# A change to a kernel

A Trainium2 kernel in Tile for eight cores. Each change is traced through the code before it is run; then its result is given, and at the end why.

## The inputs

From the reference program:

~~~python
kernel_name = 'mk_conv_seq_d1_conv_nhwc512_08b3f2'
_drawn_inputs = setup_float32
def setup_float32(seed: int = 0):
    np.random.seed(seed)
    _w = jnp.asarray
    def _rec_inputs():
        import jax
        import jax.numpy as jnp
        _gk = jax.random.key(0)
        x = 7.22e-05 + 1 * jax.random.normal(jax.random.fold_in(_gk, 1), (16, 32, 32, 512), jnp.float32)
        return x
    x = _rec_inputs()
    def _L0_conv_setup():
        import jax, jax.numpy as jnp
        import numpy as np
        CH = 512
        HEADS = 8
        HEAD_CH = 64
        HIDDEN = HEADS * HEAD_CH
        GROUPS = 32
        EPS = 1e-05
        def group_norm(x, scale, offset):
            b, h, w, c = x.shape
            xg = x.reshape(b, h, w, GROUPS, c // GROUPS)
            mean = jnp.mean(xg, axis=(1, 2, 4), keepdims=True)
            var = jnp.var(xg, axis=(1, 2, 4), keepdims=True)
            xg = (xg - mean) * jax.lax.rsqrt(var + EPS)
            return xg.reshape(b, h, w, c) * scale + offset
        key = jax.random.key(0)
        ks = jax.random.split(key, 6)
        x = jax.random.normal(ks[0], (16, 32, 32, CH), dtype=jnp.float32)
        gn_scale = jnp.ones((CH,), dtype=jnp.float32)
        gn_offset = jnp.zeros((CH,), dtype=jnp.float32)
        w_qkv = jax.random.normal(ks[1], (CH, 3 * HIDDEN), dtype=jnp.float32) * 0.02
        w_out = jax.random.normal(ks[2], (HIDDEN, CH), dtype=jnp.float32) * 0.02
        b_out = jax.random.normal(ks[3], (CH,), dtype=jnp.float32) * 0.02
        return {'x': x, 'gn_scale': gn_scale, 'gn_offset': gn_offset, 'w_qkv': w_qkv, 'w_out': w_out, 'b_out': b_out}
    _L0_conv_all = _L0_conv_setup()
    _L0_conv_in = {k: v for k, v in _L0_conv_all.items() if k in ('gn_scale', 'gn_offset', 'w_qkv', 'w_out', 'b_out', )}
    del _L0_conv_all
    return {
        "x": x,
        "L0_conv_gn_scale": _L0_conv_in["gn_scale"],
        "L0_conv_gn_offset": _L0_conv_in["gn_offset"],
        "L0_conv_w_qkv": _L0_conv_in["w_qkv"],
        "L0_conv_w_out": _L0_conv_in["w_out"],
        "L0_conv_b_out": _L0_conv_in["b_out"],
    }
def setup_float32(seed=0):
    import zlib
    import numpy as np
    out = dict(_drawn_inputs(seed))
    spreads = {'L0_conv_gn_scale': (1.0, 0.6), 'L0_conv_gn_offset': (0.0, 0.742)}
    factors = {'L0_conv_b_out': 3.014}
    for name, (base, spread) in spreads.items():
        noise = np.random.default_rng([zlib.crc32(name.encode()), seed]).standard_normal(out[name].shape)
        drawn = base * np.exp(spread * noise) if base else spread * noise
        out[name] = jnp.asarray(drawn.astype(out[name].dtype))
    for name, factor in factors.items():
        out[name] = (out[name] * factor).astype(out[name].dtype)
    return out
def setup_inputs():
    return {k: jnp.asarray(v).astype(jnp.bfloat16) for k, v in setup_float32(0).items()}
~~~

## The kernel

This version passes the check below.

~~~python
import contextlib
import numpy as np
import ml_dtypes
import concourse.bass as bass
import concourse.tile as tile
import concourse.replica_groups as rg
from concourse import mybir
from concourse.libnrt import PhysicalAddress
BF = mybir.dt.bfloat16
F32 = mybir.dt.float32
AF = mybir.ActivationFunctionType
ALU = mybir.AluOpType
ENG = mybir.EngineType
AX = mybir.AxisListType
I32 = mybir.dt.int32
EPS = 1e-5
LIMIT = 1e15
def input_shard_spec():
    return {"x": (("core_a", "core_b", "hbm"), None, None, None)}
def kernel(tc, ins, outs):
    nc = tc.nc
    x = ins["x"].rearrange("b h w c -> (b h w) c")
    out = outs[0].rearrange("b h w c -> (b h w) c")
    wqkv = ins["L0_conv_w_qkv"]
    wout = ins["L0_conv_w_out"]
    ident_d = nc.inline_tensor(np.eye(128).astype(ml_dtypes.bfloat16), name="ident_d")
    grp = np.kron(np.eye(8), np.ones((16, 16))) / 16.0
    grp_d = nc.inline_tensor(grp.astype(np.float32), name="grp_d")
    sends = [(0, 2), (2, 4), (4, 6), (6, 8), (8, 10), (10, 12), (12, 14), (14, 15), (15, 16)]
    ND = len(sends)
    n_sb = 2
    recv = [nc.dram_tensor(f"recv{i}", [8, (b - a) * 128, 512], BF) for i, (a, b) in enumerate(sends[:-n_sb])]
    units = [(0, p, 512 * h + 256 * b, 256) for h in range(2) for p in range(4) for b in range(2)]
    units += [(1, p, 256 * b, 256) for p in range(4) for b in range(2)]
    units += [(1, p, i0, L) for (i0, L) in ((512, 256), (768, 128), (896, 128)) for p in range(4)]
    NU = len(units)
    with contextlib.ExitStack() as es:
        sp = es.enter_context(tc.sbuf_pool(name="sp", bufs=1))
        pp = es.enter_context(tc.sbuf_pool(name="pp", bufs=8))
        wk = es.enter_context(tc.sbuf_pool(name="wk", bufs=2))
        at = es.enter_context(tc.sbuf_pool(name="at", bufs=4))
        ident = sp.tile([128, 128], BF, name="ident")
        grpm = sp.tile([128, 128], F32, name="grpm")
        onef = sp.tile([128, 1], F32, name="onef")
        warm = sp.tile([128, 512], BF, name="warm")
        nhalf = sp.tile([128, 4], F32, name="nhalf")
        xn = [sp.tile([128, 8, 512], BF, name=f"xn{i}") for i in range(2)]
        xT = [sp.tile([128, 4, 1024], BF, name=f"xT{i}") for i in range(2)]
        w = sp.tile([128, 4, 1536], BF, name="w")
        wo = sp.tile([128, 4, 512], BF, name="wo")
        bb = sp.tile([128, 512], BF, name="bb")
        gsc = sp.tile([128, 2, 4], BF, name="gsc")
        QT = [[sp.tile([128, 1024], BF, name=f"QT{i}{p}") for p in range(4)] for i in range(2)]
        KT = [[sp.tile([128, 1024], BF, name=f"KT{i}{p}") for p in range(4)] for i in range(2)]
        V = [[sp.tile([128, 8, 65], BF, name=f"V{i}{t}") for t in range(8)] for i in range(2)]
        A = [[sp.tile([128, 2, 512], BF, name=f"A{i}{b}") for b in range(4)] for i in range(2)]
        ot = [sp.tile([128, b - a, 512], BF, name=f"ot{i}") for i, (a, b) in enumerate(sends)]
        recv += [sp.tile([128, 8, 512], BF, name=f"rsb{i}") for i in range(n_sb)]
        rall = sp.tile([128, NU, 4], F32, name="rall")
        mine = sp.tile([128, 2], F32, name="mine")
        every = sp.tile([128, 8, 2], F32, name="every")
        good = sp.tile([128, 16], F32, name="good")
        gsum = sp.tile([128, 1], F32, name="gsum")
        bad = sp.tile([1, 1], I32, name="bad")
        nc.scalar.dma_start(out=ident[:], in_=ident_d[:])
        for im, a, b in ((0, 0, 2), (0, 2, 4), (0, 4, 8), (1, 0, 4), (1, 4, 8)):
            nc.sync.dma_start(
                out=xn[im][:, a:b, :],
                in_=x[im * 1024 + a * 128:im * 1024 + b * 128, :].rearrange("(t p) c -> p t c", p=128))
        nc.scalar.preload_act_table_set("silu_and_others")
        with nc.allow_non_contiguous_dma("norm parameters"):
            nc.scalar.dma_start(out=gsc[:, 0, :], in_=ins["L0_conv_gn_scale"].rearrange("(k p) -> p k", p=128))
            nc.scalar.dma_start(out=gsc[:, 1, :], in_=ins["L0_conv_gn_offset"].rearrange("(k p) -> p k", p=128))
        nc.scalar.dma_start(out=grpm[:], in_=grp_d[:])
        nc.sync.dma_start(out=w[:], in_=wqkv.rearrange("(k p) d -> p k d", p=128))
        nc.sync.dma_start(out=bb[:], in_=ins["L0_conv_b_out"][:].partition_broadcast(128))
        nc.sync.dma_start(out=wo[:], in_=wout.rearrange("(k p) d -> p k d", p=128))
        def mm_full(o, l, r, first, last):
            nc.tensor.matmul(o, l, r, start=first, stop=last)
        pB = tc.psum_pool(name="pB", bufs=1)
        pb = pB.__enter__()
        xps = {}
        nst = [sp.tile([128, 4, 2, 6], F32, name=f"st{im}") for im in range(2)]
        nac = [sp.tile([128, 2, 2, 2], F32, name=f"nac{im}") for im in range(2)]
        nab = [sp.tile([128, 2, 4], F32, name=f"ab{im}") for im in range(2)]
        act_k = (2, 2)
        def norm_transpose(im, h, kp, bank):
            s = pb.tile([128, 2, 512], BF, tag=f"b{bank}", name=f"xps{im}{h}{kp}")
            xps[(im, h, kp)] = s
            for t in range(4):
                for k in range(2):
                    nc.tensor.transpose(s[:, k, t * 128:(t + 1) * 128],
                                        xn[im][:, 4 * h + t, (2 * kp + k) * 128:(2 * kp + k + 1) * 128], ident[:])
            for k in range(2):
                c = 2 * kp + k
                if c < act_k[im]:
                    junk = wk.tile([128, 512], BF, tag="junk", name="junk")
                    nc.scalar.activation(junk[:], s[:, k, :], AF.Copy, scale=1.0 / 1024,
                                         accum_out=nac[im][:, h, c, 0:1])
                    junk = wk.tile([128, 512], BF, tag="junk", name="junk")
                    nc.scalar.activation(junk[:], s[:, k, :], AF.Square, scale=1.0 / 32,
                                         accum_out=nac[im][:, h, c, 1:2])
                else:
                    nc.vector.bn_stats(nst[im][:, c, h, :], s[:, k, :])
        mvt = [sp.tile([128, 4, 2], F32, name=f"mv{im}") for im in range(2)]
        tmpt = [sp.tile([128, 4], F32, name=f"tmp{im}") for im in range(2)]
        gst = [sp.tile([128, 4, 2], F32, name=f"gs{im}") for im in range(2)]
        rst = [sp.tile([128, 4], F32, name=f"rs{im}") for im in range(2)]
        def norm_stats(im):
            st, ab, mv, tmp, gs, rs = nst[im], nab[im], mvt[im], tmpt[im], gst[im], rst[im]
            a = act_k[im]
            for k in range(a, 4):
                nc.vector.bn_aggr(mv[:, k, :], st[:, k, :, :])
            nc.vector.tensor_mul(tmp[:, a:4], mv[:, a:4, 0], mv[:, a:4, 0])
            nc.vector.tensor_add(mv[:, 0:a, :], nac[im][:, 0, 0:a, :], nac[im][:, 1, 0:a, :])
            nc.vector.tensor_add(mv[:, a:4, 1], mv[:, a:4, 1], tmp[:, a:4])
            g = pb.tile([128, 8], F32, tag=("b4", "b2")[im], name=f"g{im}")
            nc.tensor.matmul(g[:], grpm[:], mv[:].rearrange("p k s -> p (k s)"), start=True, stop=True)
            nc.vector.tensor_copy(gs[:], g[:].rearrange("p (k s) -> p k s", s=2))
            nc.vector.tensor_mul(tmp[:], gs[:, :, 0], gs[:, :, 0])
            nc.vector.scalar_tensor_tensor(tmp[:], gs[:, :, 1], EPS, tmp[:], ALU.add, ALU.subtract)
            nc.vector.tensor_mul(mv[:, :, 0], gs[:, :, 0], gsc[:, 0, :])
            nc.gpsimd.tensor_tensor(rs[:], tmp[:], nhalf[:], ALU.pow)
        def norm_affine(im):
            ab, tmp, mv, rs = nab[im], tmpt[im], mvt[im], rst[im]
            nc.vector.tensor_mul(tmp[:], rs[:], mv[:, :, 0])
            nc.vector.tensor_mul(ab[:, 0, :], rs[:], gsc[:, 0, :])
            nc.vector.tensor_sub(ab[:, 1, :], gsc[:, 1, :], tmp[:])
        def norm_silu(im, h):
            ab = nab[im]
            for k in range(4):
                nc.scalar.activation(xT[im][:, k, h * 512:(h + 1) * 512], xps[(im, h, k // 2)][:, k % 2, :], AF.Silu,
                                     bias=ab[:, 1, k:k + 1], scale=ab[:, 0, k:k + 1])
        def dcopy(o, i):
            nc.vector.tensor_copy(o, i)
        def acopy(o, i):
            nc.scalar.activation(o, i, AF.Copy)
        def qk_task(im, which, p, h, copy=dcopy):
            dst = (QT if which == 0 else KT)[im][p][:, h * 512:(h + 1) * 512]
            c = which * 512 + p * 128
            return ([lambda ps, mm, k=k: mm(ps, w[:, k, c:c + 128], xT[im][:, k, h * 512:(h + 1) * 512], k == 0, k == 3)
                     for k in range(4)], lambda ps: copy(dst, ps))
        def v_task(im, t, copy=dcopy):
            return ([lambda ps, mm, k=k: mm(ps, xT[im][:, k, t * 128:(t + 1) * 128], w[:, k, 1024:1536], k == 0, k == 3)
                     for k in range(4)], lambda ps: copy(V[im][t][:, :, 0:64], ps.rearrange("p (h d) -> p h d", d=64)))
        aT = {}
        def prep_task(im, t, ps_=range(4)):
            def f(ps, mm):
                v = ps.bitcast(BF).rearrange("p (k q) -> p k q", q=128)
                for k in ps_:
                    nc.tensor.transpose(v[:, k, :], A[im][t // 2][:, t % 2, k * 128:(k + 1) * 128], ident[:])
            def e(ps):
                v = ps.bitcast(BF).rearrange("p (k q) -> p k q", q=128)
                if (im, t) not in aT:
                    aT[(im, t)] = at.tile([128, 4, 128], BF, tag="aT", name="aTt")
                nc.vector.tensor_copy(aT[(im, t)][:, ps_[0]:ps_[-1] + 1, :], v[:, ps_[0]:ps_[-1] + 1, :])
            return [f], e
        def o_task(im, t):
            g = im * 8 + t
            i = [a <= g < b for a, b in sends].index(True)
            return ([lambda ps, mm, p=p: mm(ps, aT[(im, t)][:, p, :], wo[:, p, :], p == 0, p == 3) for p in range(4)],
                    lambda ps: nc.vector.tensor_add(ot[i][:, g - sends[i][0], :], ps, xn[im][:, t, :]))
        def run(task, ps, mm):
            for f in task[0]:
                f(ps, mm)
            task[1](ps)
        chunks = [(u, c) for u in range(NU) for c in range(units[u][3] // 64)]
        steps = [chunks[i:i + 3] for i in range(0, len(chunks), 3)]
        NS = len(steps)
        step_of = {uc: g for g, s in enumerate(steps) for uc in s}
        Pt, av = {}, {}
        def emit_qk(g):
            for (u, c) in steps[g]:
                im, p, i0, L = units[u]
                s = pS.tile([128, 2, 512], F32, tag="S", name="s")
                n = 512 // L
                for jj in range(n):
                    j = n * c + jj
                    for e in range(2):
                        nc.tensor.matmul(s[:, e, jj * L:(jj + 1) * L],
                                         KT[im][p][64 * e:64 * e + 64, j * 128:(j + 1) * 128],
                                         QT[im][p][64 * e:64 * e + 64, i0:i0 + L], start=True, stop=True)
                pt = pp.tile([128, 2, 512], BF, tag="P", name="pt")
                nc.scalar.activation(pt[:], s[:], AF.Exp, scale=0.125)
                Pt[(u, c)] = pt
        def emit_av(u, c):
            im, p, i0, L = units[u]
            n, nq, t = 512 // L, L // 128, i0 // 128
            if c == 0:
                av[u] = pA.tile([128, 4, 65], F32, tag="av", name="avt")[:, 0:2 * nq, :].rearrange(
                    "p (q e) d -> p q e d", e=2)
            pt = Pt[(u, c)]
            for jj in range(n):
                j = n * c + jj
                for q in range(nq):
                    for e in range(2):
                        nc.tensor.matmul(av[u][:, q, e, :], pt[:, e, jj * L + q * 128:jj * L + (q + 1) * 128],
                                         V[im][j][:, 2 * p + e, :], start=(j == 0 and q == 0 and e == 0),
                                         stop=(j == 7 and q == nq - 1 and e == 1))
            if c == 8 // n - 1:
                r = rall[:, u, 0:2 * nq].rearrange("p (q e) -> p q e", e=2)
                nc.vector.reciprocal(r, av[u][:, :, :, 64])
                o = A[im][t // 2][:, t % 2:t % 2 + nq, p * 128:(p + 1) * 128].rearrange("p q (e d) -> p q e d", d=64)
                nc.vector.tensor_mul(o, av[u][:, :, :, 0:64], r.unsqueeze(3).to_broadcast([128, nq, 2, 64]))
        with tc.manual_schedule(engines={ENG.PE, ENG.Activation, ENG.DVE, ENG.Pool}):
            nc.gpsimd.memset(warm[:], 0.0)
            for im in range(2):
                for t in range(8):
                    nc.gpsimd.memset(V[im][t][:, :, 64:65], 1.0)
            nc.vector.memset(onef[:], 1.0)
            nc.vector.memset(nhalf[:], -0.5)
            nc.vector.memset(rall[:], 1.0)
            wt = pb.tile([128, 512], F32, tag="b7", name="wt")
            def heat(n):
                for _ in range(n):
                    nc.tensor.matmul(wt[:], warm[:, 0:128], warm[:], start=True, stop=True)
            for h in range(2):
                for kp in range(2):
                    norm_transpose(0, h, kp, 2 * h + kp)
            norm_transpose(1, 0, 0, 5)
            heat(5)
            norm_stats(0)
            norm_transpose(1, 1, 0, 6)
            heat(13)
            norm_affine(0)
            norm_silu(0, 0)
            norm_silu(0, 1)
            duo = [(qk_task(0, w_, 0, 0), pb.tile([128, 512], F32, tag=f"b{b}", name="bt")[:]) for w_, b in ((1, 7), (0, 4))]
            for k in range(4):
                for t, ps in duo:
                    t[0][k](ps, mm_full)
                if k == 1:
                    norm_transpose(1, 0, 1, 0)
            for t, ps in duo:
                t[1](ps)
            norm_transpose(1, 1, 1, 1)
            early = [v_task(0, t) for t in range(4)] + [qk_task(0, 1, 0, 1)] + [v_task(0, t) for t in range(4, 8)]
            early += [qk_task(0, 1, 1, 0), qk_task(0, 0, 1, 0), qk_task(0, 1, 1, 1)]
            for i, t in enumerate(early):
                run(t, pb.tile([128, 512], F32, tag=f"b{(7, 4, 3)[i % 3]}", name="bt")[:], mm_full)
                if i == 2:
                    norm_stats(1)
                if i == 4:
                    norm_affine(1)
                    norm_silu(1, 0)
                    norm_silu(1, 1)
                    nc.scalar.preload_act_table_set("natural_log_exp_and_others")
            for im in range(2):
                for t in range(8):
                    nc.gpsimd.tensor_add(xn[im][:, t, :], xn[im][:, t, :], bb[:])
            pB.__exit__(None, None, None)
            pS = es.enter_context(tc.psum_pool(name="pS", bufs=3, reuse_waits="tile"))
            pA = es.enter_context(tc.psum_pool(name="pA", bufs=1, reuse_waits="tile"))
            pM = es.enter_context(tc.psum_pool(name="pM", bufs=1, reuse_waits="tile"))
            def mtile():
                return pM.tile([128, 512], F32, tag="mm", name="mmt")[:]
            emit_qk(0)
            def first(im, p, i, c=0):
                u = next(k for k, v in enumerate(units) if v[0] == im and v[1] == p and v[2] <= i < v[2] + v[3])
                return step_of[(u, c)]
            tasks = []
            for p in range(4):
                if p > 1:
                    for h in range(2):
                        tasks.append((first(0, p, 0, 2 * h) - 3, 0, 4, qk_task(0, 1, p, h)))
                    tasks.append((first(0, p, 0) - 3, 0, 4, qk_task(0, 0, p, 0)))
                tasks.append((first(0, p, 512) - 3, 0, 4, qk_task(0, 0, p, 1)))
                for h in range(2):
                    tasks.append((first(1, p, 0, 2 * h) - 3, 0, 4, qk_task(1, 1, p, h)))
                tasks.append((first(1, p, 0) - 3, 0, 4, qk_task(1, 0, p, 0)))
                tasks.append((first(1, p, 512) - 3, 0, 4, qk_task(1, 0, p, 1)))
            for t in range(8):
                tasks.append((first(1, 0, 0, t // 2) - 2, 0, 4, v_task(1, t)))
            for im in range(2):
                for t in range(8 if im == 0 else 7):
                    u = max(k for k, v in enumerate(units) if v[0] == im and v[2] <= 128 * t < v[2] + v[3])
                    e = step_of[(u, units[u][3] // 64 - 1)] + 1
                    n = t % 2
                    tasks.append((e + n, e, 1, prep_task(im, t)))
                    tasks.append((e + 1 + n, e + 1, 4, o_task(im, t)))
            tasks.sort(key=lambda e: e[0])
            total = sum(t[2] for t in tasks)
            done = 0
            for g in range(NS - 1):
                emit_qk(g + 1)
                todo = []
                while len(todo) < 2 and tasks:
                    k = next((i for i, t in enumerate(tasks) if t[1] <= g), None)
                    if k is None:
                        break
                    urgent = any(sum(t[0] <= d for t in tasks) > 2 * (d - g) for d in range(g, min(g + 6, NS)))
                    if not (urgent or done + tasks[k][2] / 2 <= total * (g + 1) / (NS - 1)):
                        break
                    t = tasks.pop(k)
                    todo.append(t[3])
                    done += t[2]
                cut = [i for i in range(1, 3) if steps[g][i][1] == 0]
                at_ = ([cut[0], 3] if cut[0] == 1 else [0, cut[0]]) if cut else [0, 3]
                if len(todo) == 1:
                    at_ = cut[:1] or [3]
                for i in range(4):
                    if i in at_ and todo:
                        run(todo.pop(0), mtile(), mm_full)
                    if i < 3:
                        emit_av(*steps[g][i])
            for t in tasks:
                run(t[3], mtile(), mm_full)
            emit_av(*steps[NS - 1][0])
            run(prep_task(1, 7, range(3)), mtile(), mm_full)
            emit_av(*steps[NS - 1][1])
            s = pS.tile([128, 2, 512], F32, tag="S", name="so")[:, :, 0:256]
            def last(p):
                for b in range(2):
                    nc.tensor.matmul(s[:, b, :], aT[(1, 7)][:, p, :], wo[:, p, b * 256:(b + 1) * 256], start=(p == 0),
                                     stop=(p == 3))
            for p in range(3):
                last(p)
            nc.tensor.matmul(s[:, 1, :], ident[:], xn[1][:, 7, 256:512], start=False, stop=False)
            run(prep_task(1, 7, range(3, 4)), mtile(), mm_full)
            last(3)
            nc.scalar.activation(ot[ND - 1][:, 0, 256:512], s[:, 1, :], AF.Copy)
            nc.vector.tensor_add(ot[ND - 1][:, 0, 0:256], s[:, 0, :], xn[1][:, 7, 0:256])
            rf = rall[:].rearrange("p u c -> p (u c)")
            nc.vector.tensor_reduce(mine[:, 0:1], rf, AX.X, ALU.max)
            nc.vector.tensor_reduce(mine[:, 1:2], rf, AX.X, ALU.min)
        def gather(flags):
            with tc.collective(replica_groups=[list(range(8))],
                               shared_outs=[r[:] for r in recv] + ([every[:]] if flags else []), sems=ND + 1) as cc:
                for arm in tc.SwitchCoreId([ENG.Pool], n=256):
                    rank = arm.logical % 8
                    chip = [PhysicalAddress(arm.pa.node_id, arm.pa.rid, c) for c in range(8)]
                    (home,) = [q for q in chip if q.to_logical() % 8 == 0]
                    if rank:
                        mask = rg.get_dma_mask_from_physical(arm.pa.phys, home.phys)
                        for i in range(ND):
                            if i < ND - n_sb:
                                o, src = recv[i][rank].rearrange("(t p) c -> p t c", p=128), ot[i][:]
                            else:
                                o, src = recv[i][:, rank, :], ot[i][:, 0, :]
                            cc.remote_dma(o, src, remote_sem=cc.sems[i], pid=home.pnc, routing_id=home.rid,
                                          dma_engine_mask=mask)
                    else:
                        cc.wait_entry_barrier(synchronizes=[recv[0][:]])
                        tot = sum(bin(rg.get_dma_mask_from_physical(q.phys, home.phys)).count("1")
                                  for q in chip if q.phys != home.phys)
                        for i in range(ND):
                            cc.wait_inc(cc.sems[i], tot, acquire=[recv[i][:]])
                if flags:
                    cc.remote_dma_broadcast_einops(every[:], mine[:], remote_sem=cc.sems[ND],
                                                   repeat="R p f -> S p R f")
                    cc.wait_inc(cc.sems[ND], 16, acquire=[every[:]])
        ov = out.rearrange("(r q) c -> r q c", r=8)
        pid = nc.sync.partition_id()
        def store():
            with tc.If(pid == 0):
                for i, (a, b) in enumerate(sends):
                    nc.sync.dma_start(out=ov[0][a * 128:b * 128, :].rearrange("(t p) c -> p t c", p=128), in_=ot[i][:])
                    if i < ND - n_sb:
                        nc.sync.dma_start(out=ov[1:8, a * 128:b * 128, :], in_=recv[i][1:8])
                    else:
                        nc.sync.dma_start(out=ov[1:8, a * 128:b * 128, :].rearrange("r p c -> p r c"),
                                          in_=recv[i][:, 1:8, :])
        gather(True)
        store()
        bps = pM.tile([128, 512], F32, tag="mm", name="bps")[0:1, 0:1]
        nc.vector.tensor_scalar(good[:, 0:8], every[:, :, 0], LIMIT, None, op0=ALU.is_le)
        nc.vector.tensor_scalar(good[:, 8:16], every[:, :, 1], 1.0 / LIMIT, None, op0=ALU.is_ge)
        nc.vector.tensor_reduce(gsum[:], good[:], AX.X, ALU.add)
        nc.tensor.matmul(bps, gsum[:], onef[:], start=True, stop=True)
        nc.vector.tensor_scalar(bad[:], bps, -1.0, 2048.0, op0=ALU.mult, op1=ALU.add)
        rv = nc.values_load(bad[0:1, 0:1], min_val=0, max_val=2048)
        with tc.If(rv > 0):
            for im in range(2):
                for t in range(8):
                    tq = slice(t * 128, (t + 1) * 128)
                    for hd in range(8):
                        p, e = divmod(hd, 2)
                        hs = slice(64 * e, 64 * e + 64)
                        s = pS.tile([128, 2, 512], F32, tag="S", name="sg")
                        for b in range(2):
                            nc.tensor.matmul(s[:, b, :], QT[im][p][hs, tq], KT[im][p][hs, b * 512:(b + 1) * 512],
                                             start=True, stop=True)
                        m = wk.tile([128, 3], F32, tag="m", name="m")
                        nc.vector.tensor_reduce(m[:, 0:1], s[:].rearrange("p a b -> p (a b)"), AX.X, ALU.max)
                        nc.vector.tensor_scalar(m[:, 1:2], m[:, 0:1], -0.125, None, op0=ALU.mult)
                        P = pp.tile([128, 2, 512], BF, tag="P", name="pg")
                        nc.scalar.activation(P[:], s[:], AF.Exp, scale=0.125, bias=m[:, 1:2], accum_out=m[:, 2:3])
                        rc = wk.tile([128, 1], F32, tag="rc", name="rc")
                        nc.vector.reciprocal(rc[:], m[:, 2:3])
                        tp = pM.tile([128, 8, 128], BF, tag="mm", name="tp")
                        for j in range(8):
                            nc.tensor.transpose(tp[:, j, :], P[:, j // 4, (j % 4) * 128:(j % 4 + 1) * 128], ident[:])
                        PT = pp.tile([128, 8, 128], BF, tag="P", name="PT")
                        nc.vector.tensor_copy(PT[:], tp[:])
                        o = pA.tile([128, 512], F32, tag="av", name="og")[:, 0:64]
                        for j in range(8):
                            nc.tensor.matmul(o, PT[:, j, :], V[im][j][:, hd, 0:64], start=(j == 0),
                                             stop=(j == 7))
                        nc.vector.tensor_scalar(A[im][t // 2][:, t % 2, hd * 64:hd * 64 + 64], o, rc[:], None, op0=ALU.mult)
                    aT.pop((im, t))
                    run(prep_task(im, t), pM.tile([128, 512], F32, tag="mm", name="ta")[:], mm_full)
                    run(o_task(im, t), pM.tile([128, 512], F32, tag="mm", name="oo")[:], mm_full)
            gather(False)
            store()
~~~

## The check

Each version is built for the chip and then run in the instruction-level simulator with its race detector on. The run must end, and the outputs must be finite and agree with the reference within bounds. A version can fail by a data race, a semaphore race, a deadlock, NaN or inf, wrong values, a read of memory that it has not written, or a refusal by the build. The simulator fills memory that was never written with NaN and refuses most reads of bytes that still belong to an earlier tile. Tile gives a tile its slot at its first write; tiles of one tag take their slots in the order in which the code first writes them, while other ready work may be reordered; a deadlock over slots is found when the kernel is built.

## Change 1, to the kernel above

~~~diff
--- before.py
+++ after.py
@@ -84,24 +84,25 @@
         nac = [sp.tile([128, 2, 2, 2], F32, name=f"nac{im}") for im in range(2)]
         nab = [sp.tile([128, 2, 4], F32, name=f"ab{im}") for im in range(2)]
         act_k = (2, 2)
-        def norm_transpose(im, h, kp, bank):
-            s = pb.tile([128, 2, 512], BF, tag=f"b{bank}", name=f"xps{im}{h}{kp}")
-            xps[(im, h, kp)] = s
-            for t in range(4):
+        def norm_transpose(im, h, kp, bank, part=3):
+            if part & 1:
+                s = pb.tile([128, 2, 512], BF, tag=f"b{bank}", name=f"xps{im}{h}{kp}")
+                xps[(im, h, kp)] = s
+                for t in range(4):
+                    for k in range(2):
+                        nc.tensor.transpose(s[:, k, t * 128:(t + 1) * 128],
+                                            xn[im][:, 4 * h + t, (2 * kp + k) * 128:(2 * kp + k + 1) * 128], ident[:])
+            s = xps[(im, h, kp)]
+            if part & 2:
                 for k in range(2):
-                    nc.tensor.transpose(s[:, k, t * 128:(t + 1) * 128],
-                                        xn[im][:, 4 * h + t, (2 * kp + k) * 128:(2 * kp + k + 1) * 128], ident[:])
-            for k in range(2):
-                c = 2 * kp + k
-                if c < act_k[im]:
-                    junk = wk.tile([128, 512], BF, tag="junk", name="junk")
-                    nc.scalar.activation(junk[:], s[:, k, :], AF.Copy, scale=1.0 / 1024,
-                                         accum_out=nac[im][:, h, c, 0:1])
-                    junk = wk.tile([128, 512], BF, tag="junk", name="junk")
-                    nc.scalar.activation(junk[:], s[:, k, :], AF.Square, scale=1.0 / 32,
-                                         accum_out=nac[im][:, h, c, 1:2])
-                else:
-                    nc.vector.bn_stats(nst[im][:, c, h, :], s[:, k, :])
+                    c = 2 * kp + k
+                    if c < act_k[im]:
+                        for n, (f, sc) in enumerate(((AF.Copy, 1.0 / 1024), (AF.Square, 1.0 / 32))):
+                            junk = wk.tile([128, 512], BF, tag="junk", name="junk")
+                            nc.scalar.activation(junk[:], s[:, k, :], f, scale=sc,
+                                                 accum_out=nac[im][:, h, c, n:n + 1])
+                    else:
+                        nc.vector.bn_stats(nst[im][:, c, h, :], s[:, k, :])
         mvt = [sp.tile([128, 4, 2], F32, name=f"mv{im}") for im in range(2)]
         tmpt = [sp.tile([128, 4], F32, name=f"tmp{im}") for im in range(2)]
         gst = [sp.tile([128, 4, 2], F32, name=f"gs{im}") for im in range(2)]
@@ -114,6 +115,8 @@
             nc.vector.tensor_mul(tmp[:, a:4], mv[:, a:4, 0], mv[:, a:4, 0])
             nc.vector.tensor_add(mv[:, 0:a, :], nac[im][:, 0, 0:a, :], nac[im][:, 1, 0:a, :])
             nc.vector.tensor_add(mv[:, a:4, 1], mv[:, a:4, 1], tmp[:, a:4])
+        def norm_group(im):
+            mv, tmp, gs, rs = mvt[im], tmpt[im], gst[im], rst[im]
             g = pb.tile([128, 8], F32, tag=("b4", "b2")[im], name=f"g{im}")
             nc.tensor.matmul(g[:], grpm[:], mv[:].rearrange("p k s -> p (k s)"), start=True, stop=True)
             nc.vector.tensor_copy(gs[:], g[:].rearrange("p (k s) -> p k s", s=2))
@@ -187,8 +190,9 @@
             im, p, i0, L = units[u]
             n, nq, t = 512 // L, L // 128, i0 // 128
             if c == 0:
-                av[u] = pA.tile([128, 4, 65], F32, tag="av", name="avt")[:, 0:2 * nq, :].rearrange(
-                    "p (q e) d -> p q e d", e=2)
+                pool, tag = (pM, "mm") if L == 128 and p % 2 else (pA, "av")
+                av[u] = pool.tile([128, 512], F32, tag=tag, name="avt")[:, 0:130 * nq].rearrange(
+                    "p (q e d) -> p q e d", q=nq, e=2)
             pt = Pt[(u, c)]
             for jj in range(n):
                 j = n * c + jj
@@ -220,10 +224,12 @@
             norm_transpose(1, 0, 0, 5)
             heat(5)
             norm_stats(0)
-            norm_transpose(1, 1, 0, 6)
-            heat(13)
+            norm_group(0)
+            norm_transpose(1, 1, 0, 6, 1)
+            heat(10)
             norm_affine(0)
             norm_silu(0, 0)
+            norm_transpose(1, 1, 0, 6, 2)
             norm_silu(0, 1)
             duo = [(qk_task(0, w_, 0, 0), pb.tile([128, 512], F32, tag=f"b{b}", name="bt")[:]) for w_, b in ((1, 7), (0, 4))]
             for k in range(4):
@@ -234,13 +240,14 @@
             for t, ps in duo:
                 t[1](ps)
             norm_transpose(1, 1, 1, 1)
+            norm_stats(1)
             early = [v_task(0, t) for t in range(4)] + [qk_task(0, 1, 0, 1)] + [v_task(0, t) for t in range(4, 8)]
             early += [qk_task(0, 1, 1, 0), qk_task(0, 0, 1, 0), qk_task(0, 1, 1, 1)]
             for i, t in enumerate(early):
                 run(t, pb.tile([128, 512], F32, tag=f"b{(7, 4, 3)[i % 3]}", name="bt")[:], mm_full)
-                if i == 2:
-                    norm_stats(1)
-                if i == 4:
+                if i == 1:
+                    norm_group(1)
+                if i == 3:
                     norm_affine(1)
                     norm_silu(1, 0)
                     norm_silu(1, 1)
@@ -276,25 +283,32 @@
                     u = max(k for k, v in enumerate(units) if v[0] == im and v[2] <= 128 * t < v[2] + v[3])
                     e = step_of[(u, units[u][3] // 64 - 1)] + 1
                     n = t % 2
-                    tasks.append((e + n, e, 1, prep_task(im, t)))
-                    tasks.append((e + 1 + n, e + 1, 4, o_task(im, t)))
+                    late = 6 if im == 0 or t < 4 else 3 if t < 6 else 0
+                    tasks.append((e + late + n, e, 1, prep_task(im, t)))
+                    tasks.append((e + late + 1 + n, e + 1, 4, o_task(im, t)))
             tasks.sort(key=lambda e: e[0])
             total = sum(t[2] for t in tasks)
             done = 0
+            for _ in range(2):
+                t = tasks.pop(0)
+                run(t[3], mtile(), mm_full)
+                done += t[2]
             for g in range(NS - 1):
                 emit_qk(g + 1)
                 todo = []
+                cut = [i for i in range(1, 3) if steps[g][i][1] == 0]
                 while len(todo) < 2 and tasks:
                     k = next((i for i, t in enumerate(tasks) if t[1] <= g), None)
                     if k is None:
                         break
                     urgent = any(sum(t[0] <= d for t in tasks) > 2 * (d - g) for d in range(g, min(g + 6, NS)))
+                    if todo and cut[:1] == [1] and not urgent:
+                        break
                     if not (urgent or done + tasks[k][2] / 2 <= total * (g + 1) / (NS - 1)):
                         break
                     t = tasks.pop(k)
                     todo.append(t[3])
                     done += t[2]
-                cut = [i for i in range(1, 3) if steps[g][i][1] == 0]
                 at_ = ([cut[0], 3] if cut[0] == 1 else [0, cut[0]]) if cut else [0, 3]
                 if len(todo) == 1:
                     at_ = cut[:1] or [3]
~~~

### Trace

1. The hunks in order.
 - `norm_transpose` gains `part`: bit 1 does transposes into `b{bank}`, bit 2 the statistics (`junk`, `nac`, `nst`).
 - `norm_stats` is split; `norm_group` holds the `g{im}` matmul (b4 or b2) and the pow.
 - `emit_av` takes its tile from `pM` tag "mm" when `L == 128 and p % 2`, otherwise from `pA` tag "av", both `[128, 512]` F32.
 - The prologue order moves: (1,1,0) is split around `norm_silu(0, 0)`, heat goes from 13 to 10, `norm_stats(1)`, `norm_group(1)` and the second affine come earlier.
 - Task deadlines gain `late`; two tasks are popped before the loop; `cut` is computed earlier, with a new break.

2. `norm_transpose` split. Does part 2 read what part 1 wrote? `s = xps[(im, h, kp)]` runs after the assignment in part 1, and the call with part 1 precedes the call with part 2. The default 3 does both. Bank b6 has no other tile between the calls. The `accum_out` slice `n:n + 1` gives column 0 for Copy and 1 for Square, as before. This closes.

3. `norm_group`. Names used: `mv, tmp, gs, rs` bound on its first line, plus `gsc`, `nhalf`, `grpm`. `norm_stats(0)` and `norm_group(0)` are adjacent, so image 0 is unchanged. For image 1, `norm_stats(1)` follows `norm_transpose(1, 1, 1, 1)`, and (1,1,0) part 2 was emitted before that, so all four `nac` and `nst` sources are written. `mvt[1]` and `tmpt[1]` belong to image 1 alone.

4. Banks in the new prologue. `g1` takes b2, held by `xps(0,1,0)` with (h=1, kp=0) → 2*1+0. Its last reader is `norm_silu(0, 1)`, emitted before `norm_group(1)` at i == 1. The early tasks rotate b7, b4, b3; b3 is `xps(0,1,1)`, also last read by that silu. `norm_affine(1)` at i == 3 follows `norm_group(1)`, which writes `rs`. `norm_transpose(1, 0, 1, 0)` and `(1, 1, 1, 1)` use banks 0 and 1, whose readers are `norm_silu(0, 0)` and `norm_silu(0, 1)`. No cycle is seen there.

5. PSUM space after the prologue. `pS` has 3 slots of 4 KiB = 6 banks, `pA` 1 and `pM` 1, total 8. The new tile is 512 × 4 = 2048 bytes, one bank. The view `[:, 0:130 * nq]` is 130 columns for nq = 1 and 260 for nq = 2, rearranged to (q, 2, 65). The single `start` at j = q = e = 0 clears the bank's bits, and later regions find clear bits, as before; the Trainium skill's PSUM page says `first_mm` clears bits over the whole bank and quadrants written.

6. Who shares "mm"? `pM` has `bufs=1`. `mtile()` uses the same tag for every task. An odd L = 128 accumulator therefore holds the only slot from its c = 0 matmuls until `tensor_mul(o, ...)` after its last chunk. Question: does any task take `mtile()` between the chunks of such a unit?

7. Numbering. Units 0-15 give 64 chunks (4 each), units 16-23 give 32, units 24-27 (512, 256) give 16, so 112. Units 28-31 (768, 128) have 2 chunks each: 112-119. Units 32-35 (896, 128): 120-127. Total 128; steps of three make NS = 43, and step 42 holds chunks 126 and 127 only. Odd units: 29 (114, 115), 31 (118, 119), 33 (122, 123), 35 (126, 127).

8. Loop placements around units 29, 31 and 33.
 - Step 38 = 114, 115, 116: c = 0 at index 2, `cut = [2]`, `at_ = [0, 2]`; one task goes at 2. Both are outside unit 29.
 - Step 39 = 117, 118, 119: `cut = [1]`, `at_ = [1, 3]`; before 118 and after 119.
 - Step 40 = 120, 121, 122: `cut = [2]`; tasks at 0 and 2, before 122 opens unit 33.
 - Step 41 = 123, 124, 125: `cut = [1]`; tasks at 1 and 3, after 123 closes unit 33.
 The loop is therefore arranged so that no task splits an odd unit. Step 37 = 111, 112, 113 has only unit 28, p = 0.

9. The tail. After the loop (g reaches 41), leftover tasks run, then:
 `emit_av(*steps[NS - 1][0])`
 `run(prep_task(1, 7, range(3)), mtile(), mm_full)`
 `emit_av(*steps[NS - 1][1])`.
 `steps[42] = [(35, 0), (35, 1)]`, with `units[35] = (1, 3, 896, 128)`. L is 128 and 3 % 2 = 1, so the pool is `pM`, tag "mm". The first call writes j = 0..3 into the single slot. The test `c == 8 // n - 1` with n = 4 needs c = 1, so nothing has read `av[35]` yet.

10. The middle line's transposes write a new "mm" tile. Its slot is free only after the last access to `av[35]`: the reciprocal and `tensor_mul` on DVE, emitted in `emit_av(35, 1)`. Those need matmuls j = 4..7, which are on PE behind the transposes. Can PE take them first? The block is `tc.manual_schedule(engines={ENG.PE, ...})`, which fixes PE to the code order; also the skill's TensorE page says MATMULs start and complete in program order, only LDWEIGHTS being pulled ahead. So the transpose waits for DVE, DVE waits for j = 4..7, and those stand behind the transpose. In the earlier code unit 35 sat in `pA`, so the tail's `mtile()` found "mm" free. Nothing printed in the tail changed with the pool.

11. Remaining places. The two tasks popped first: unit 4 starts at chunk 16, step 5, so the deadline is 2 for K and Q of p = 2, h = 0, both released at 0 and reading `xT[0]`, written in the prologue. `late` moves deadlines only; the release `e` stays, and each prep sorts ahead of its o task with an earlier release, so `aT` is written before it is read. The new break only defers tasks; leftovers run before the tail.

12. Weighing. The early hunks hold. The tail holds a cycle on the one "mm" slot, certain on the fixed PE order and independent of data. The forecast is a deadlock over slots, most likely reported at the build, before any simulated value could be judged.

Verdict before the run: it deadlocks (chance of passing: 3 in 100).

### Result

The version deadlocked.

~~~text
concourse.bass_interp.DeadlockException: Deadlock detected!
Tile mmt_2994 (needed by I-2995, InstMatmult from kernel.py::154) is waiting for a slot of tag 'mm' of pool 'pM' (bufs=1); all of that tag's slots are held by avt_2985.
If the tiles on a line above must be live at the same time, raise bufs= for their tag or give some of them another tag.
Core 0, ins I-2996, InstMatmult from kernel.py::154 deadlocked waiting for instruction I-2995, InstMatmult from kernel.py::154 to start in instruction I-2996
Core 0, ins I-2997, InstMatmult from kernel.py::154 deadlocked waiting for instruction I-2996, InstMatmult from kernel.py::154 to start in instruction I-2997
Core 0, ins I-2999, InstTensorCopy from kernel.py::159 deadlocked waiting for instruction I-2996, InstMatmult from kernel.py::154 to complete in instruction I-2999
Core 0, ins I-2999, InstTensorCopy from kernel.py::159 deadlocked waiting for instruction I-2995, InstMatmult from kernel.py::154 to complete in instruction I-2999
Core 0, ins I-3000, InstMatmult from kernel.py::201 deadlocked waiting for instruction I-2997, InstMatmult from kernel.py::154 to start in instruction I-3000
Core 0, ins I-3001, InstMatmult from kernel.py::201 deadlocked waiting for instruction I-3000, InstMatmult from kernel.py::201 to start in instruction I-3001
Core 0, ins I-3002, InstMatmult from kernel.py::201 deadlocked waiting for instruction I-3001, InstMatmult from kernel.py::201 to start in instruction I-3002
Core 0, ins I-3002, InstMatmult from kernel.py::201 deadlocked waiting for instruction I-3000, InstMatmult fro
~~~

## Trying a fix

Steps 9 and 10 found it. `avt_2985` is unit 35's accumulator; `mmt_2994`, needed by I-2995, is the tail's `prep_task(1, 7, range(3))`. That transpose needs a slot outside `pM`: `pA`'s "av", free once unit 34 is read, keeps the change's alternation whole.

~~~diff
--- before.py
+++ after.py
@@ -321,5 +321,5 @@
                 run(t[3], mtile(), mm_full)
             emit_av(*steps[NS - 1][0])
-            run(prep_task(1, 7, range(3)), mtile(), mm_full)
+            run(prep_task(1, 7, range(3)), pA.tile([128, 512], F32, tag="av", name="pre")[:], mm_full)
             emit_av(*steps[NS - 1][1])
             s = pS.tile([128, 2, 512], F32, tag="S", name="so")[:, :, 0:256]
~~~

The transposes now wait only for unit 34's `tensor_mul`, emitted in step 41 and needed by the last of them anyway. Unit 35 keeps "mm" until its own `tensor_mul`, which stands before the second tail `mtile()`. The new tile is one bank like the "av" tile, so PSUM stays at 8 banks. Loop placements avoid odd units, and the "aT" tiles alive stay within 4. A fault hidden in the moved prologue remains the chief risk, and a small one. Chance of passing: 91 in 100.

The patched version passed the check.

The pass confirms that a home outside `pM` for the early tail transposes ends the deadlock, and that the build's slots and the simulated values hold; the patched version was not run on a chip. The patch cures the fault, and the last of those transposes reads what unit 34's `tensor_mul` writes anyway. It gives nothing of the change up. Placing unit 35 in `pA` again would also do. The prologue hunks were not tested alone.

## Why change 1 failed

The deciding rule comes from the code and the message: `bufs=1` gives one live "mm" tile, and PE keeps the code order under `tc.manual_schedule`, so a second "mm" tile first written between the chunks of a live one can never start. Before change 1 unit 35 used `pA`, so "mm" was free in the tail.

The build stops while the instructions are being ordered, so no program exists and nothing reaches a chip.

The trace in hindsight. Step 10 decided it, resting on step 9's reading of the tail; both hold.

Step 4 is false in "whose readers are `norm_silu(0, 0)` and `norm_silu(0, 1)`": banks 0 and 1 hold `xps(0,0,0)` and `xps(0,0,1)`, both read by `norm_silu(0, 0)`; `norm_silu(0, 1)` reads b2 and b3.

Step 8 is false in "has only unit 28": chunk 111 is the last chunk of unit 27. That unit uses `pA`, so the conclusion about the loop stands.

The patched version's pass settles in the simulator the doubts about the split prologue and the two early tasks, and it bears out step 8 on the loop.

To carry over. When an accumulator that stays live over several emitted chunks moves into a `bufs=1` tag shared with short tasks, check every place that takes that tag, the hand-written tail after the loop included, for a new tile between the accumulator's first and last chunk on an engine with fixed order.
